# A change to a kernel

A Trainium2 kernel in raw Bass. Each change is traced through the code before it is run; then its result is given, and at the end why.

## The inputs

From the reference program:

~~~python
kernel_name = 'mk_dlrm_tower_d1_rec_r8_1f33e9'
~~~

The reference program's inputs, by name, type and shape:

~~~text
dense_ctx: float32 [512, 16]
ids: int32 [512, 32]
tbl_0: float32 [1250, 16]
tbl_1: float32 [1250, 16]
tbl_2: float32 [1250, 16]
tbl_3: float32 [125000, 16]
tbl_4: float32 [1000, 16]
tbl_5: float32 [125000, 16]
tbl_6: float32 [1000, 16]
tbl_7: float32 [1000, 16]
tbl_8: float32 [1250, 16]
tbl_9: float32 [1000, 16]
tbl_10: float32 [1000, 16]
tbl_11: float32 [125000, 16]
tbl_12: float32 [12500, 16]
tbl_13: float32 [125000, 16]
tbl_14: float32 [1000, 16]
tbl_15: float32 [1000, 16]
tbl_16: float32 [12500, 16]
tbl_17: float32 [1250, 16]
tbl_18: float32 [1250, 16]
tbl_19: float32 [1250, 16]
tbl_20: float32 [1000, 16]
tbl_21: float32 [12500, 16]
tbl_22: float32 [12500, 16]
tbl_23: float32 [1250, 16]
tbl_24: float32 [125000, 16]
tbl_25: float32 [12500, 16]
tbl_26: float32 [125000, 16]
tbl_27: float32 [1250, 16]
tbl_28: float32 [1250, 16]
tbl_29: float32 [12500, 16]
tbl_30: float32 [1250, 16]
tbl_31: float32 [1250, 16]
W_top1: float32 [208, 512]
b_top1: float32 [512]
W_top2: float32 [512, 256]
b_top2: float32 [256]
W_top3: float32 [256, 1]
L0_rec_W0: float32 [32, 32, 64]
L0_rec_W1: float32 [32, 64, 64]
L0_rec_W2: float32 [32, 64, 64]
~~~

## The kernel

This version passes the check below. Parts that the changes do not touch are left out, as marked.

~~~python
from contextlib import ExitStack
import concourse.bass as bass
from concourse import mybir
F32 = mybir.dt.float32
I32 = mybir.dt.int32
ALU = mybir.AluOpType
ACT = mybir.ActivationFunctionType
AX_X = mybir.AxisListType.X
P = 128
BATCH, FIELDS, DIM, HID = 512, 32, 16, 64
CHUNK = 32
N = CHUNK * DIM
PAIR = 2 * N
PAIRS = BATCH // (2 * CHUNK)
STREAMS = 2
MREP = 4
HROWS = P // MREP
TILES = FIELDS // MREP
HHALF = HID // HROWS
L0TILES = FIELDS // 2 // MREP
QUART = 4
GATHERS = 2 * CHUNK // QUART
F_TOP1, F_TOP2 = 512, 256
BLOCKS = [(pair, half * N, N, half * GATHERS // 2, GATHERS // 2) for pair in range(2) for half in range(2)]
BLOCKS += [(pair, 0, PAIR, 0, GATHERS) for pair in range(2, PAIRS)]
LAST = len(BLOCKS) - 1
def stream(b):
    return BLOCKS[b][0] % STREAMS
def blocks_before(b):
    return [a for a in range(b) if BLOCKS[a][0] == BLOCKS[b][0] - STREAMS]
def turn(b):
    return sum(1 for a in range(b) if stream(a) == stream(b))
BEGUN = [(0, 0), (1, 0), (0, 1), (2, 0), (1, 1), (0, 2), (2, 1), (1, 2), (0, 3), (2, 2), (1, 3), (0, 4),
         (2, 3), (0, 5), (1, 4), (1, 5), (0, 6), (2, 4), (2, 5), (0, 7), (1, 6), (1, 7), (2, 6), (0, 8),
         (2, 7), (0, 9), (1, 8), (1, 9), (2, 8), (2, 9)]
INSIDE = {}
DIRECT = (0, 1, 2, 3)
SPREAD = [(1, 0), (2, 0), (1, 1), (2, 1), (1, 2), (2, 2), (1, 3), (2, 3), (1, 7)]
POOL_TILES = {(1, 0): 0, (2, 0): 0, (1, 1): 0, (2, 1): 0, (1, 2): 0, (2, 2): 4, (1, 3): 0, (2, 3): 4,
              (1, 4): 4, (1, 5): 4, (2, 4): 2, (2, 5): 4, (1, 6): 4, (1, 7): 4, (2, 6): 5, (2, 7): 6,
              (1, 8): 6, (1, 9): 6, (2, 8): 4, (2, 9): 3}
FIRST_GATHERS = 27
GATHERS_IN = {(2, 2): (43, 0, 0, 1), (0, 4): (12,), (2, 3): (0, 1, 0, 0), (1, 4): (4, 2, 1, 0),
              (1, 5): (1, 1, 0, 2), (0, 6): (3,), (2, 4): (1, 1), (2, 5): (5, 2, 3, 1), (0, 7): (5,),
              (1, 6): (3, 1, 2, 1), (1, 7): (0, 4, 0, 0), (2, 6): (1, 0, 0, 0, 0)}
SPLIT = {8: (3, 3, 2), 7: (3, 2, 2), 6: (3, 3), 5: (3, 2), 4: (2, 2), 3: (3,), 2: (2,)}
SPLIT_LAST = (2, 2, 1)
VTILES = 9
WARMING = 30
PRING = 4
FRING = 3
RRING = 3
GRING = 4
IN_FLIGHT = 3
IN_FLIGHT_DIRECT = 6
LOADS = [('scratch', 0), ('fields', 0), ('scratch', 1), ('fields', 1), ('scratch', 2), ('fields', 2), ('scratch', 3), ('fields', 3), ('scratch', 4), ('operands', 4), ('scratch', 5), ('operands', 5), ('fields', 4), ('fields', 5), ('scratch', 6), ('operands', 6), ('scratch', 7), ('operands', 7), ('fields', 6), ('fields', 7), ('scratch', 8), ('operands', 8), ('scratch', 9), ('operands', 9), ('fields', 8), ('fields', 9)]
def fields_order(b):
    return range(TILES) if not POOL_TILES[(1, b)] else [0, 1, 6, 2, 3, 7, 4, 5]
# ... lines 59 to 71 left out
def pool_units(step):
    layer, b = step
    if layer == 0:
        return [(0, L0TILES)] if b not in DIRECT else []
    return [(1, t) for t in range(TILES - POOL_TILES[step], TILES)]
# ... lines 77 to 90 left out
def vector_program():
    program = []
    for step in BEGUN:
        mine = [(step, u) for u in range(len(vector_units(step)))]
        if step in INSIDE:
            at = next(i for i, (outer, u) in enumerate(program)
                      if outer == BEGUN[BEGUN.index(step) - 1] and u == INSIDE[step])
            program[at:at] = mine
        else:
            program += mine
    return program
# ... lines 102 to 121 left out
VECTOR = vector_program()
def vectors_to(step):
    return max(i for i, (of, _) in enumerate(VECTOR) if of == step) + 1
def source(step):
    return step[0] - 1, step[1]
def spread_from_gathered(step):
    return step[0] == 0 and step[1] in DIRECT
OWN, ACROSS = -1, L0TILES
DIRECT_FACTORS = [(OWN, 0), (1, 2), (3, ACROSS)]
def factor_entry(step, u):
    g, t, _ = vector_units(step)[u]
    if spread_from_gathered(step):
        g = next(e for e, held in enumerate(DIRECT_FACTORS) if t in held)
    return step, g
FACTORS = list(dict.fromkeys(factor_entry(step, u) for step, u in VECTOR))
FACTOR_USED = [max(i for i, (step, u) in enumerate(VECTOR)
                   if factor_entry(step, u) == entry) + 1
               for entry in FACTORS]
def factor_free(entry):
    e = FACTORS.index(entry)
    return FACTOR_USED[e - FRING] if e >= FRING else 0
def spread_after(step, g):
    if spread_from_gathered(step):
        return max(factor_free((step, g)), max(0, VECTOR.index((step, 0)) - 2))
    return max(factor_free((step, g)), min(vectors_to(source(step)) + 1, VECTOR.index((step, 0))))
TENSOR = tensor_program()
ORDER = sorted(BEGUN, key=lambda step: max(i for i, (of, who, u) in enumerate(TENSOR) if of == step))
POOLS = [(step, u) for step in BEGUN for u in range(len(pool_units(step)))]
POOLS_USED = [(step, u) for step, who, u in TENSOR if who == "p"]
assert VECTOR == [(step, u) for step, who, u in TENSOR if who == "v"]
assert sorted(POOLS) == sorted(POOLS_USED)
def pools_to(step):
    return max([i + 1 for i, (of, _) in enumerate(POOLS) if of == step], default=0)
def pools_used_to(step):
    return max([i + 1 for i, (of, _) in enumerate(POOLS_USED) if of == step], default=0)
SPREADS = [(step, g) for step, who, g in TENSOR if who == "spread"]
WAVES = [(step, g) for step, who, g in TENSOR if who == "wave"]
COPIED = [step for step in BEGUN if step in SPREAD and pool_units(step)]
def places():
    at, out = 0, []
    for step, u in VECTOR:
        nt = vector_units(step)[u][2]
        if at + nt > VTILES:
            at = 0
        over = [j for j, (first, tiles, _) in enumerate(out) if first < at + nt and at < first + tiles]
        out.append((at, nt, over[-1] + 1 if over else 0))
        at += nt
    return out
PLACES = places()
PLANE = [entry for entry in POOLS if entry[0][0]]
PRODUCT_USED = [POOLS_USED.index(entry) + 1 for entry in PLANE]
COLUMNS = [0]
for _step, _u in VECTOR:
    COLUMNS.append(COLUMNS[-1] + vector_units(_step)[_u][2] * BLOCKS[_step[1]][2])
def sum_places():
    places, due = {}, list(ORDER)
    for i in range(len(VECTOR)):
        while due and vectors_to(due[0]) <= i + 1 and COLUMNS[i + 1] - COLUMNS[vectors_to(due[0])] >= 6 * PAIR:
            places.setdefault(i, []).append(due.pop(0))
    return places, due
SUMS_AFTER, SUMS_LAST = sum_places()
RELU_LAG, SPREAD_LAG, RELAY_LAG, OWN_LEAD = PAIR, PAIR, 9 * PAIR, 2 * PAIR
def scalar_program():
    due = []
    for step in BEGUN:
        due.append((COLUMNS[vectors_to(step)] + RELU_LAG, "relu", step, 0))
        for g in range(HHALF if step[0] else 1):
# ... lines 189 to 194 left out
            elif step[0]:
                due.append((max(free, COLUMNS[vectors_to(source(step))] + RELAY_LAG), "put", step, g))
            else:
                first = COLUMNS[VECTOR.index((step, 0))]
                due.append((max(free, first - OWN_LEAD), "put", step, g))
    puts, late = sorted((item for item in due if item[1] != "relu"), key=lambda item: FACTORS.index(item[2:])), 0
    for k, (at, *work) in enumerate(puts):
        late = max(late, at)
        puts[k] = (late, *work)
    due = [item for item in due if item[1] == "relu"] + puts
    return [work for _, *work in sorted(due, key=lambda item: item[0])]
SCALAR = scalar_program()
PUT = [(step, g) for what, step, g in SCALAR if what == "put"]
assert [step for what, step, g in SCALAR if what == "relu"] == ORDER
assert [step for what, step, g in SCALAR if what == "copy"] == COPIED
def cin_dlrm(nc, table, ids, first_row, unit, turned, across, w0a, w0b, w0c, w1, w2, wt1, bt1, wt2, bt2, wt3, dense, out):
    with ExitStack() as ctx:
        def sb(name, shape, dt=F32):
            return ctx.enter_context(nc.sbuf_tensor(name, shape, dt))
        def ps(name, shape):
            return ctx.enter_context(nc.psum_tensor(name, shape, F32))
        def sem(name):
            return ctx.enter_context(nc.semaphore(name))
        fields_dram = [nc.dram_tensor(f"fields{b}", (2 * FIELDS, block[2]), F32).ap()
                       for b, block in enumerate(BLOCKS)]
        ids_sb = sb("ids_sb", [P, PAIRS * GATHERS], I32)
        first_sb = sb("first_sb", [P, 1], I32)
        index = sb("index", [P, PAIRS * GATHERS], I32)
        gathered = sb("gathered", [P, GRING, GATHERS, DIM])
        own = [sb(f"own{s}", [P, PAIR]) for s in range(STREAMS)]
        rotated = [sb(f"rotated{s}", [P, L0TILES, PAIR]) for s in range(STREAMS)]
# ... lines 226 to 229 left out
        vz = sb("vz", [P, VTILES, PAIR])
# ... lines 231 to 234 left out
        across_sb = sb("across_sb", [P, P])
        w0c_sb = sb("w0c_sb", [P, QUART, HID])
        w_sb = [sb("w0_sb", [P, L0TILES, HID]),
                sb("w1_sb", [P, HHALF * TILES, HID]), sb("w2_sb", [P, HHALF * TILES, HID])]
        feats = [sb(f"feats{layer}", [P, PAIRS, CHUNK]) for layer in range(3)]
        wt3_sb = sb("wt3_sb", [P, F_TOP2 // P])
        bt1_sb = sb("bt1_sb", [P, F_TOP1 // P])
        bt2_sb = sb("bt2_sb", [P, F_TOP2 // P])
        w0a_sb = vz[:, 0, 0:L0TILES * HID]
        w0b_sb = vz[:, 1, 0:L0TILES * HID]
        wt1_sb = rotated[0][:, 0, 0:F_TOP1]
        wt1d_sb = rotated[0][:, 0, F_TOP1:2 * F_TOP1]
        wt2_sb = rotated[0][:, 1, :].rearrange("p (m n) -> p m n", n=F_TOP2)
        stack01 = rotated[0][:, 2, 0:BATCH]
        stack2 = rotated[0][:, 2, BATCH:2 * BATCH]
        top1 = vz[:, 0:2, :].rearrange("p a (m n) -> p (a m) n", n=BATCH)
        top2 = vz[:, 2, :].rearrange("p (m n) -> p m n", n=BATCH)
        y_sb = vz[0:1, 3, 0:BATCH]
        factor = [ps(f"factor{n}", [P, 2, N]) for n in range(FRING)]
        acc = ps("acc", [P, 2, N])
        ids_in = sem("ids_in")
        index_ready = sem("index_ready")
        rows_in = [sem(f"rows_in{b}") for b in range(len(BLOCKS))]
        scratch_in = [[sem(f"scratch_in{s}_{c}") for c in range(2)] for s in range(STREAMS)]
        own_in = [sem(f"own_in{s}") for s in range(STREAMS)]
        rotated_in = [[sem(f"rotated_in{s}_{t}") for t in range(L0TILES)] for s in range(STREAMS)]
        opposite_in = [sem(f"opposite_in{s}") for s in range(STREAMS)]
        fields_in = [[sem(f"fields_in{s}_{t}") for t in range(TILES)] for s in range(STREAMS)]
        w0_in, w0_ready, w1_in, w2_in = sem("w0_in"), sem("w0_ready"), sem("w1_in"), sem("w2_in")
        unit_in = sem("unit_in")
        wave_done, own_copied = sem("wave_done"), sem("own_copied")
        top_in, stack01_in, stack2_in = sem("top_in"), sem("stack01_in"), sem("stack2_in")
        factor_put, factor_spread, hidden_copied = sem("factor_put"), sem("factor_spread"), sem("hidden_copied")
        vz_ready, vz_used = sem("vz_ready"), sem("vz_used")
        pz_ready, pz_used = sem("pz_ready"), sem("pz_used")
        relu_done, sums_done = sem("relu_done"), sem("sums_done")
        relayed = [[sem(f"relayed{s}_{g}") for g in range(HHALF)] for s in range(STREAMS)]
        top1_ps, top1_done = sem("top1_ps"), sem("top1_done")
        top2_ps, top2_done = sem("top2_ps"), sem("top2_done")
        y_ps, y_done, out_done = sem("y_ps"), sem("y_done"), sem("out_done")
        def factor_of(step, g):
            half = BLOCKS[step[1]][2] // 2
            return factor[FACTORS.index((step, g)) % FRING][:, :, 0:half]
        def acc_of(step, ab):
            return acc[ab * HID:(ab + 1) * HID, ORDER.index(step) % 2, 0:BLOCKS[step[1]][2] // 2]
        def relu_of(step):
            return relu_out[ORDER.index(step) % RRING][:, 0:BLOCKS[step[1]][2] // 2]
        def hidden_of(step, g):
            _, col, cols, _, _ = BLOCKS[step[1]]
            return hidden[stream(step[1])][:, g, col:col + cols]
        def slot_of(step, held):
            g = next(e for e, of in enumerate(DIRECT_FACTORS) if held in of)
            half = BLOCKS[step[1]][2] // 2
            at = DIRECT_FACTORS[g].index(held) * half
            return factor[FACTORS.index((step, g)) % FRING][:, :, at:at + half]
        def quarter_rows(b):
            pair, _, _, first, rows = BLOCKS[b]
            return gathered[:, pair % GRING, first:first + rows, :].rearrange("p b d -> p (b d)")
        def operands_in(b):
            return 16 * sum(1 for a in range(b + 1) if a not in DIRECT and stream(a) == stream(b))
        def landed(b):
            return 16 * (turn(b) + 1)
        def relay_count(step):
            return 32 * sum(1 for of in BEGUN[:BEGUN.index(step) + 1] if of not in SPREAD and of[0]
                            and stream(of[1]) == stream(step[1]))
        def pools_read(step):
            return max([pools_to(of) for of in BEGUN[:BEGUN.index(step)]
                        if of[0] and pool_units(of) and stream(of[1]) == stream(step[1])], default=0)
        def top1_bank(m):
            return factor[m // 2][:, m % 2, :]
        def top2_bank(m):
            return factor[2][:, m, :]
        block = ctx.enter_context(nc.Block())
        @block.sync
        def _(sp):
            sp.dma_start(ids_sb[:, :], ids).then_inc(ids_in, 16)
            sp.dma_start(first_sb[:, :], first_row).then_inc(ids_in, 16)
            sp.dma_start(unit_sb[:, :], unit).then_inc(unit_in, 16)
            sp.dma_start(turned_sb[:, :, :], turned).then_inc(unit_in, 16)
            sp.dma_start(across_sb[:, :], across).then_inc(unit_in, 16)
            sp.dma_start(w0a_sb, w0a).then_inc(w0_in, 16)
            sp.dma_start(w0b_sb, w0b).then_inc(w0_in, 16)
            sp.dma_start(w0c_sb[:, :, :], w0c).then_inc(w0_in, 16)
            sp.dma_start(w_sb[1][:, :, :], w1).then_inc(w1_in, 16)
            sp.dma_start(w_sb[2][:, :, :], w2).then_inc(w2_in, 16)
            sp.dma_start(wt3_sb[:, :], wt3).then_inc(top_in, 16)
            sp.dma_start(bt1_sb[:, :], bt1).then_inc(top_in, 16)
            sp.dma_start(bt2_sb[:, :], bt2).then_inc(top_in, 16)
            def scratch(b):
                pair, _, _, first, rows = BLOCKS[b]
                sp.wait_ge(rows_in[b], 16 * rows)
                for c in range(1 if b in DIRECT else 2):
                    copy = fields_dram[b][c * FIELDS:(c + 1) * FIELDS, :]
                    sp.dma_start(copy.rearrange("m (q x) -> q m x", q=QUART),
                                 quarter_rows(b)) \
                      .then_inc(scratch_in[stream(b)][c], 16)
            def layer0_operands(b):
# ... lines 332 to 347 left out
                for t in range(L0TILES):
                    turned = bass.AP(span.tensor, span.offset + MREP * t * cols,
                                     [[cols, FIELDS], [cols, MREP], [1, cols]])
                    if len(sent) >= IN_FLIGHT:
                        sp.wait_ge(sent[-IN_FLIGHT], operands_in(b))
                    sp.dma_start(rotated[s][:, t, col:col + cols], turned).then_inc(rotated_in[s][t], 16)
                    sent.append(rotated_in[s][t])
            def field_tiles(b):
                _, col, cols, _, _ = BLOCKS[b]
                span, s = fields_dram[b], stream(b)
                for a in blocks_before(b):
                    sp.wait_ge(vz_ready, vectors_to((2, a)))
                    if pool_units((2, a)):
                        sp.wait_ge(pz_ready, pools_to((2, a)))
                if b in DIRECT:
                    sp.wait_ge(scratch_in[s][0], landed(b))
                order = fields_order(b)
                flying = IN_FLIGHT_DIRECT if b in DIRECT else IN_FLIGHT
                for k, t in enumerate(order):
                    each = bass.AP(span.tensor, span.offset + MREP * t * cols,
                                   [[0, HROWS], [cols, MREP], [1, cols]])
                    if b - 1 in DIRECT and stream(b - 1) == s:
                        sp.wait_ge(fields_in[s][t], landed(b - 1))
                    if k >= flying:
                        sp.wait_ge(fields_in[s][order[k - flying]], landed(b))
                    sp.dma_start(fields[s][:, t, col:col + cols], each).then_inc(fields_in[s][t], 16)
            for what, b in LOADS:
                if what == "scratch":
                    scratch(b)
                elif what == "operands":
                    layer0_operands(b)
                else:
                    field_tiles(b)
            sp.wait_ge(vz_ready, vectors_to((0, LAST - 1)))
            sp.dma_start(wt1_sb, wt1[0:2 * HID, :]).then_inc(top_in, 16)
            sp.dma_start(wt1d_sb[0:HID + DIM, :], wt1[2 * HID:3 * HID + DIM, :]).then_inc(top_in, 16)
            sp.dma_start(stack2[HID:HID + DIM, :], dense).then_inc(top_in, 16)
            sp.dma_start(wt2_sb, wt2.rearrange("(m p) n -> p m n", p=P)).then_inc(top_in, 16)
            half_cols = BATCH // 2
            for layer in range(2):
                sp.wait_ge(sums_done, ORDER.index((layer, LAST)) + 1)
                for ab in range(2):
                    sp.dma_start(stack01[layer * HID:(layer + 1) * HID, ab * half_cols:(ab + 1) * half_cols],
                                 feats[layer][ab * HID:(ab + 1) * HID, :, :].rearrange("p c j -> p (c j)")) \
                      .then_inc(stack01_in, 16)
            sp.wait_ge(sums_done, len(ORDER))
            for ab in range(2):
                sp.dma_start(stack2[0:HID, ab * half_cols:(ab + 1) * half_cols],
                             feats[2][ab * HID:(ab + 1) * HID, :, :].rearrange("p c j -> p (c j)")) \
                  .then_inc(stack2_in, 16)
        @block.gpsimd
        def _(pool):
            def gather(i):
                pair, j = divmod(i, GATHERS)
                b = next(b for b, (of, _, _, first, rows) in enumerate(BLOCKS)
                         if of == pair and first <= j < first + rows)
                if j == 0 and pair >= GRING:
                    before = max(a for a in range(len(BLOCKS)) if BLOCKS[a][0] == pair - GRING)
                    for a in range(before):
                        if BLOCKS[a][0] == pair - GRING:
                            pool.wait_ge(vz_ready, vectors_to((0, a)))
                    pool.wait_ge(scratch_in[stream(before)][0], landed(before))
                    if before in DIRECT:
                        pool.wait_ge(vz_ready, vectors_to((0, before)))
                    else:
                        pool.wait_ge(scratch_in[stream(before)][1], operands_in(before))
                        pool.wait_ge(pz_ready, pools_to((0, before)))
                nc.gpsimd.indirect_dma_start(
                    gathered[:, pair % GRING, j, :], None, table,
                    bass.IndirectOffsetOnAxis(ap=index[:, i:i + 1], axis=0)).then_inc(rows_in[b], 16)
            def opposite_product(step):
                _, col, cols, _, _ = BLOCKS[step[1]]
                s, quarter = stream(step[1]), cols // QUART
                pool.wait_ge(opposite_in[s], operands_in(step[1]))
                if step[1] - 1 not in DIRECT:
                    pool.wait_ge(pz_used, pools_used_to((0, step[1] - 1)))
                nc.gpsimd.tensor_tensor(oz[:, 0:quarter], quarter_rows(step[1]), opposite[s][:, :],
                                        ALU.mult).then_inc(pz_ready, 1)
            def product(step, u):
                _, col, cols, _, _ = BLOCKS[step[1]]
                s = stream(step[1])
                g, t = pool_units(step)[u]
                if step[0] == 1:
                    pool.wait_ge(fields_in[s][t], landed(step[1]))
                if u == 0 and step in SPREAD:
                    pool.wait_ge(hidden_copied, COPIED.index(step) + 1)
                elif u == 0:
                    pool.wait_ge(relayed[s][g], relay_count(step))
                at = PLANE.index((step, u))
                if at >= PRING:
                    pool.wait_ge(pz_used, PRODUCT_USED[at - PRING])
                nc.gpsimd.tensor_tensor(pz[:, at % PRING, 0:cols], fields[s][:, t, col:col + cols],
                                        hidden_of(step, g), ALU.mult).then_inc(pz_ready, 1)
            pool.wait_ge(ids_in, 32)
            nc.gpsimd.tensor_tensor(index[:, :], ids_sb[:, :], first_sb[:, :].broadcast_to([P, PAIRS * GATHERS]),
                                    ALU.add).then_inc(index_ready, 1)
            pool.wait_ge(index_ready, 1)
            for i in range(FIRST_GATHERS):
                gather(i)
            sent = FIRST_GATHERS
            for step, u in POOLS:
                if step in GATHERS_IN:
                    for i in range(sent, sent + GATHERS_IN[step][u]):
                        gather(i)
                    sent += GATHERS_IN[step][u]
                if step[0] == 0:
                    opposite_product(step)
                else:
                    product(step, u)
            assert sent == PAIRS * GATHERS, sent
        @block.vector
        def _(dve):
            dve.wait_ge(w0_in, 48)
            nc.vector.tensor_tensor(w_sb[0][:, :, :].rearrange("p t k -> p (t k)"), w0a_sb, w0b_sb,
                                    ALU.add).then_inc(w0_ready, 1)
            def product(i):
                step, u = VECTOR[i]
# ... lines 465 to 469 left out
                if free:
                    dve.wait_ge(vz_used, free)
                if spread_from_gathered(step):
                    direct_product(step, t, nt, at)
                    return
                if step in SPREAD:
                    dve.wait_ge(factor_spread, SPREADS.index((step, g)) + 1)
                    if g == 1 and step in COPIED:
                        dve.wait_ge(hidden_copied, COPIED.index(step) + 1)
                else:
                    dve.wait_ge(factor_put, PUT.index((step, g)) + 1)
                for tile in range(t, t + nt):
                    if layer == 0:
                        dve.wait_ge(rotated_in[s][tile], operands_in(b))
                    elif layer == 1 and g == 0:
                        dve.wait_ge(fields_in[s][tile], landed(b))
                src = fields[s] if layer else rotated[s]
                half = cols // 2
# ... lines 488 to 491 left out
            def direct_product(step, t, nt, at):
                _, col, cols, _, _ = BLOCKS[step[1]]
                half, quarter = cols // 2, cols // QUART
                dve.wait_ge(factor_spread, SPREADS.index(factor_entry(step, vector_units(step).index((0, t, nt)))) + 1)
                if t == ACROSS:
                    nc.vector.tensor_tensor(vz[:, at, 0:quarter], quarter_rows(step[1]),
                                            slot_of(step, t)[:, 0, 0:quarter], ALU.mult).then_inc(vz_ready, 1)
                    return
                dve.wait_ge(own_copied, DIRECT.index(step[1]) + 1)
                whole = own[stream(step[1])][:, col:col + cols].rearrange("p (a n) -> p a n", n=half)
                if nt == 1:
# ... lines 503 to 509 left out
            def dim_sums(step):
                layer, b = step
                pair, col, cols, _, _ = BLOCKS[b]
                first, count = col // DIM // 2, cols // DIM // 2
                dve.wait_ge(relu_done, ORDER.index(step) + 1)
                nc.vector.tensor_reduce(feats[layer][:, pair, first:first + count],
                                        relu_of(step).rearrange("p (b d) -> p b d", d=DIM),
                                        op=ALU.add, axis=AX_X).then_inc(sums_done, 1)
            for i in range(len(VECTOR)):
                product(i)
                for done in SUMS_AFTER.get(i, []):
                    dim_sums(done)
            for done in SUMS_LAST:
                dim_sums(done)
        @block.scalar
        def _(act):
            def put_factor(step, g):
                _, col, cols, _, _ = BLOCKS[step[1]]
                s = stream(step[1])
                if factor_free((step, g)):
                    act.wait_ge(vz_ready, factor_free((step, g)))
                if step[0] == 0:
                    act.wait_ge(own_in[s], operands_in(step[1]))
                    src = own[s][:, col:col + cols]
                else:
                    act.wait_ge(relayed[s][g], relay_count(step))
                    src = hidden_of(step, g)
                nc.scalar.activation(factor_of(step, g), src.rearrange("p (a n) -> p a n", a=2),
                                     ACT.Copy).then_inc(factor_put, 1)
            def copy_own(step):
                _, col, cols, _, _ = BLOCKS[step[1]]
                act.wait_ge(factor_spread, SPREADS.index((step, 0)) + 1)
                nc.scalar.activation(own[stream(step[1])][:, col:col + cols].rearrange("p (a n) -> p a n", a=2),
                                     slot_of(step, OWN), ACT.Copy).then_inc(own_copied, 1)
            def copy_hidden(step, g):
                act.wait_ge(factor_spread, SPREADS.index((step, g)) + 1)
                if pools_read(step):
                    act.wait_ge(pz_ready, pools_read(step))
                nc.scalar.activation(hidden_of(step, g).rearrange("p (a n) -> p a n", a=2), factor_of(step, g),
                                     ACT.Copy).then_inc(hidden_copied, 1)
            def relu(step):
                n = ORDER.index(step)
                act.wait_ge(vz_used, vectors_to(step))
                if pool_units(step):
                    act.wait_ge(pz_used, pools_used_to(step))
                if n >= RRING:
                    layer, b = before = ORDER[n - RRING]
                    act.wait_ge(sums_done, n - RRING + 1)
                    if (layer + 1, b) in SPREAD:
                        act.wait_ge(factor_spread, SPREADS.index(((layer + 1, b), 1)) + 1)
                    elif layer < 2:
                        for g in range(HHALF):
                            act.wait_ge(relayed[stream(b)][g], relay_count((layer + 1, b)))
                half = BLOCKS[step[1]][2] // 2
                nc.scalar.activation(relu_of(step), acc[:, n % 2, 0:half], ACT.Relu).then_inc(relu_done, 1)
            def relay(step):
                _, col, cols, _, _ = BLOCKS[step[1]]
                s = stream(step[1])
                act.wait_ge(relu_done, ORDER.index(step) + 1)
                if pools_read((step[0] + 1, step[1])):
                    act.wait_ge(pz_ready, pools_read((step[0] + 1, step[1])))
                for g in range(HHALF):
                    for ab in range(2):
                        row, at = ab * HID + g * HROWS, col + ab * cols // 2
                        act.dma_start(hidden[s][:, g, at:at + cols // 2],
                                      relu_of(step)[row:row + HROWS, None, :]
                                      .broadcast_to([HROWS, MREP, cols // 2])).then_inc(relayed[s][g], 16)
            for what, step, g in SCALAR:
                if what == "put":
                    put_factor(step, g)
                elif what == "own":
                    copy_own(step)
                elif what == "copy":
                    copy_hidden(step, g)
                else:
                    relu(step)
                    if step[0] < 2 and (step[0] + 1, step[1]) not in SPREAD:
                        relay(step)
            act.wait_ge(top_in, 112)
            for m in range(F_TOP1 // P):
                act.wait_ge(top1_ps, m + 1)
                nc.scalar.activation(top1[:, m, :], top1_bank(m),
                                     ACT.Relu, bias=bt1_sb[:, m:m + 1]).then_inc(top1_done, 1)
            for m in range(F_TOP2 // P):
                act.wait_ge(top2_ps, m + 1)
                nc.scalar.activation(top2[:, m, :], top2_bank(m), ACT.Relu,
                                     bias=bt2_sb[:, m:m + 1]).then_inc(top2_done, 1)
            act.wait_ge(y_ps, 1)
            nc.scalar.activation(y_sb, acc[0:1, 0, :], ACT.Copy).then_inc(y_done, 1)
            act.wait_ge(y_done, 1)
            for ab in range(2):
                act.dma_start(out.rearrange("(c a j) o -> o a c j", a=2, j=CHUNK)[:, ab, :, :],
                              y_sb[:, ab * (BATCH // 2):(ab + 1) * (BATCH // 2)]
                              .rearrange("o (c j) -> o c j", j=CHUNK)).then_inc(out_done, 16)
            act.wait_ge(out_done, 32)
        @block.tensor
        def _(pe):
            def spread(step, g):
                before, half = source(step), BLOCKS[step[1]][2] // 2
                pe.wait_ge(relu_done, ORDER.index(before) + 1)
                if factor_free((step, g)):
                    pe.wait_ge(vz_ready, factor_free((step, g)))
                for ab in range(2):
                    row = ab * HID + g * HROWS
                    last = nc.tensor.matmul(factor_of(step, g)[:, ab, :], unit_sb[row:row + HROWS, :],
                                            relu_of(before)[row:row + HROWS, :], start=True, stop=True)
                last.then_inc(factor_spread, 1)
            def spread_gathered(step, g, wave):
                b = step[1]
                rows, quarter = quarter_rows(b), BLOCKS[b][2] // QUART
                if wave:
                    pe.wait_ge(wave_done, WAVES.index((step, g)) + 1)
                else:
                    pe.wait_ge(rows_in[b], 16 * BLOCKS[b][4])
                    if factor_free((step, g)):
                        pe.wait_ge(vz_ready, factor_free((step, g)))
                for held in DIRECT_FACTORS[g]:
                    if held == ACROSS:
# ... lines 628 to 634 left out
                if wave and ACROSS in DIRECT_FACTORS[g]:
                    last = nc.tensor.matmul(slot_of(step, ACROSS)[:, 0, 0:quarter], across_sb[:, :], rows,
                                            start=True, stop=True)
                last.then_inc(factor_spread if wave else wave_done, 1)
            def contract(step, who, u, start, stop):
                layer, b = step
                cols = BLOCKS[b][2]
                half, quarter = cols // 2, cols // QUART
                if start and ORDER.index(step) >= 2:
                    pe.wait_ge(relu_done, ORDER.index(step) - 1)
                if who == "v":
                    g, t, nt = vector_units(step)[u]
                    i = VECTOR.index((step, u))
                    pe.wait_ge(vz_ready, i + 1)
                    at = PLACES[i][0]
                    pieces = [(g * TILES + t + j, vz[:, at + j, 0:cols]) for j in range(nt)]
                    quarters = vz[:, at, 0:quarter]
                else:
                    g, t = pool_units(step)[u]
                    pe.wait_ge(pz_ready, POOLS.index((step, u)) + 1)
                    pieces = [(g * TILES + t, pz[:, PLANE.index((step, u)) % PRING, 0:cols])] if layer else []
                    quarters = oz[:, 0:quarter]
                if layer == 0 and t == L0TILES:
                    pieces = []
                    for q in (0, 2, 1, 3):
                        part = slice(q % 2 * quarter, (q % 2 + 1) * quarter)
                        last = nc.tensor.matmul(acc_of(step, q // 2)[:, part], w0c_sb[:, q, :], quarters,
                                                start=False, stop=q % 2 == 1)
                for j, (kt, z) in enumerate(pieces):
                    for ab in range(2):
                        last = nc.tensor.matmul(acc_of(step, ab), w_sb[layer][:, kt, :],
                                                z[:, ab * half:(ab + 1) * half],
                                                start=start and j == 0, stop=stop and j == len(pieces) - 1)
                last.then_inc(vz_used if who == "v" else pz_used, 1)
            pe.wait_ge(unit_in, 48)
            for _ in range(WARMING):
                nc.tensor.matmul(acc[:, 1, 0:P], unit_sb[:, :], unit_sb[:, :], start=True, stop=True)
            pe.wait_ge(w0_ready, 1)
            pe.wait_ge(w1_in, 16)
            pe.wait_ge(w2_in, 16)
            for at, (step, who, u) in enumerate(TENSOR):
                if who == "wave" or who == "spread" and spread_from_gathered(step):
                    spread_gathered(step, u, 0 if who == "wave" else 1)
                elif who == "spread":
                    spread(step, u)
                else:
                    mine = [k for k, item in enumerate(TENSOR) if item[0] == step and item[1] in ("v", "p")]
                    contract(step, who, u, at == mine[0], at == mine[-1])
            pe.wait_ge(top_in, 112)
            pe.wait_ge(stack01_in, 64)
            pe.wait_ge(vz_ready, len(VECTOR))
            for m in range(F_TOP1 // P):
                nc.tensor.matmul(top1_bank(m), wt1_sb[:, m * P:(m + 1) * P], stack01, start=True, stop=False)
            pe.wait_ge(stack2_in, 32)
            for m in range(F_TOP1 // P):
                nc.tensor.matmul(top1_bank(m), wt1d_sb[0:HID + DIM, m * P:(m + 1) * P], stack2[0:HID + DIM, :],
                                 start=False, stop=True).then_inc(top1_ps, 1)
            for m in range(F_TOP2 // P):
                for j in range(F_TOP1 // P):
                    if m == 0:
                        pe.wait_ge(top1_done, j + 1)
                    last = nc.tensor.matmul(top2_bank(m), wt2_sb[:, j, m * P:(m + 1) * P],
                                            top1[:, j, :], start=j == 0, stop=j == F_TOP1 // P - 1)
                last.then_inc(top2_ps, 1)
            for m in range(F_TOP2 // P):
                pe.wait_ge(top2_done, m + 1)
                last = nc.tensor.matmul(acc[0:1, 0, :], wt3_sb[:, m:m + 1], top2[:, m, :],
                                        start=m == 0, stop=m == F_TOP2 // P - 1)
            last.then_inc(y_ps, 1)
def kernel(**inputs):
    import numpy as np
    import concourse.bacc as bacc
    from concourse.bass_utils import run_bass_kernel_spmd
    tables = [inputs[f"tbl_{f}"] for f in range(FIELDS)]
    first = np.cumsum([0] + [t.shape[0] for t in tables[:-1]])
    table = np.concatenate([np.asarray(t) for t in tables], axis=0)
    ids = np.array(inputs["ids"]).reshape(PAIRS, QUART, GATHERS, FIELDS)
    for pair in {BLOCKS[b][0] for b in DIRECT}:
        ids[pair] = (ids[pair].reshape(2, 2, 2, GATHERS // 2, FIELDS).transpose(0, 2, 1, 3, 4)
                     .reshape(ids[pair].shape))
    ids = np.ascontiguousarray(ids.transpose(1, 3, 0, 2).reshape(P, PAIRS * GATHERS))
    first_row = np.ascontiguousarray(np.tile(first.astype(np.int32), QUART)[:, None])
    w0 = np.asarray(inputs["L0_rec_W0"])
    w0a = np.zeros((FIELDS, MREP, L0TILES, HID), w0.dtype)
    w0b = np.zeros((FIELDS, MREP, L0TILES, HID), w0.dtype)
    h = np.arange(FIELDS)
    for r in range(FIELDS // 2):
        w0a[:, r % MREP, r // MREP] = w0[h, (h + r) % FIELDS]
        if r:
            w0b[:, r % MREP, r // MREP] = w0[(h + r) % FIELDS, h]
    w0c = np.zeros((QUART, FIELDS, QUART, HID), w0.dtype)
    for i in range(QUART):
        w0c[i, :, i] = w0[h, (h + FIELDS // 2) % FIELDS]
    unit = np.zeros((HHALF * 2, HROWS, HROWS, MREP), np.float32)
    unit[:, np.arange(HROWS), np.arange(HROWS)] = 1
    turned = np.zeros((QUART, FIELDS, L0TILES, FIELDS, MREP), np.float32)
    across = np.zeros((QUART, FIELDS, QUART, FIELDS), np.float32)
    for r in range(FIELDS // 2):
        turned[:, (h + r) % FIELDS, r // MREP, h, r % MREP] = 1
    for i in range(QUART):
        across[i, (h + FIELDS // 2) % FIELDS, i, h] = 1
    def upper(w):
        w = np.asarray(w).reshape(TILES, MREP, HHALF, HROWS, HID).transpose(3, 1, 2, 0, 4)
        return np.ascontiguousarray(w.reshape(P, HHALF * TILES, HID))
    def columns(v, tiles):
        return np.ascontiguousarray(np.asarray(v).reshape(tiles, P).T)
    dense = np.asarray(inputs["dense_ctx"]).reshape(PAIRS, 2, CHUNK, DIM).transpose(3, 1, 0, 2)
    arrays = {
        "table": table, "ids": ids, "first_row": first_row, "unit": unit.reshape(P, P),
        "turned": turned.reshape(P, L0TILES, P), "across": across.reshape(P, P),
        "w0a": w0a.reshape(P, -1), "w0b": w0b.reshape(P, -1),
        "w0c": w0c.reshape(P, QUART, HID),
        "w1": upper(inputs["L0_rec_W1"]), "w2": upper(inputs["L0_rec_W2"]),
        "wt1": np.asarray(inputs["W_top1"]), "bt1": columns(inputs["b_top1"], F_TOP1 // P),
        "wt2": np.asarray(inputs["W_top2"]), "bt2": columns(inputs["b_top2"], F_TOP2 // P),
        "wt3": columns(inputs["W_top3"], F_TOP2 // P),
        "dense": np.ascontiguousarray(dense.reshape(DIM, BATCH)),
    }
    nc = bacc.Bacc("TRN2", target_bir_lowering=False, num_devices=1)
    arrays = {f"in_{k}": np.ascontiguousarray(v) for k, v in arrays.items()}
    args = [nc.dram_tensor(k, v.shape, mybir.dt.from_np(v.dtype), kind="ExternalInput").ap()
            for k, v in arrays.items()]
    out = nc.dram_tensor("out_y", (BATCH, 1), F32, kind="ExternalOutput").ap()
    cin_dlrm(nc, *args, out)
    r = run_bass_kernel_spmd(nc, [arrays], core_ids=[0])
    return r.results[0]["out_y"]
~~~

## The check

Each version is built for the chip and then run in the instruction-level simulator with its race detector on. The run must end, and the outputs must be finite and agree with the reference within bounds. A version can fail by a data race, a semaphore race, a deadlock, NaN or inf, wrong values, a read of memory that it has not written, or a refusal by the build. The simulator fills memory that was never written with NaN and refuses most reads of bytes that still belong to an earlier tile.

## Change 1, to the kernel above

~~~diff
--- before.py
+++ after.py
@@ -21,6 +21,7 @@
 QUART = 4
 GATHERS = 2 * CHUNK // QUART
 F_TOP1, F_TOP2 = 512, 256
+TOP_LOADS = 9 * 16
 BLOCKS = [(pair, half * N, N, half * GATHERS // 2, GATHERS // 2) for pair in range(2) for half in range(2)]
 BLOCKS += [(pair, 0, PAIR, 0, GATHERS) for pair in range(2, PAIRS)]
 LAST = len(BLOCKS) - 1
@@ -207,7 +208,8 @@
 PUT = [(step, g) for what, step, g in SCALAR if what == "put"]
 assert [step for what, step, g in SCALAR if what == "relu"] == ORDER
 assert [step for what, step, g in SCALAR if what == "copy"] == COPIED
-def cin_dlrm(nc, table, ids, first_row, unit, turned, across, w0a, w0b, w0c, w1, w2, wt1, bt1, wt2, bt2, wt3, dense, out):
+def cin_dlrm(nc, table, ids, first_row, unit, turned, across, w0a, w0b, w0c, w1, w2, wt1, bt1, wt2,
+             bt2, wt3, wt1_dense, dense, out):
     with ExitStack() as ctx:
         def sb(name, shape, dt=F32):
             return ctx.enter_context(nc.sbuf_tensor(name, shape, dt))
@@ -243,13 +245,14 @@
         w0a_sb = vz[:, 0, 0:L0TILES * HID]
         w0b_sb = vz[:, 1, 0:L0TILES * HID]
         wt1_sb = rotated[0][:, 0, 0:F_TOP1]
-        wt1d_sb = rotated[0][:, 0, F_TOP1:2 * F_TOP1]
+        wt1c_sb = rotated[0][:, 0, F_TOP1:2 * F_TOP1]
         wt2_sb = rotated[0][:, 1, :].rearrange("p (m n) -> p m n", n=F_TOP2)
         stack01 = rotated[0][:, 2, 0:BATCH]
-        stack2 = rotated[0][:, 2, BATCH:2 * BATCH]
+        dense_sb = rotated[0][:, 2, BATCH:2 * BATCH]
+        wt1_dense_sb = rotated[0][:, 3, 0:P]
         top1 = vz[:, 0:2, :].rearrange("p a (m n) -> p (a m) n", n=BATCH)
         top2 = vz[:, 2, :].rearrange("p (m n) -> p m n", n=BATCH)
-        y_sb = vz[0:1, 3, 0:BATCH]
+        y_sb = vz[:, 3, 0:P]
         factor = [ps(f"factor{n}", [P, 2, N]) for n in range(FRING)]
         acc = ps("acc", [P, 2, N])
         ids_in = sem("ids_in")
@@ -263,14 +266,15 @@
         w0_in, w0_ready, w1_in, w2_in = sem("w0_in"), sem("w0_ready"), sem("w1_in"), sem("w2_in")
         unit_in = sem("unit_in")
         wave_done, own_copied = sem("wave_done"), sem("own_copied")
-        top_in, stack01_in, stack2_in = sem("top_in"), sem("stack01_in"), sem("stack2_in")
+        top_in, stack01_in = sem("top_in"), sem("stack01_in")
         factor_put, factor_spread, hidden_copied = sem("factor_put"), sem("factor_spread"), sem("hidden_copied")
         vz_ready, vz_used = sem("vz_ready"), sem("vz_used")
         pz_ready, pz_used = sem("pz_ready"), sem("pz_used")
         relu_done, sums_done = sem("relu_done"), sem("sums_done")
         relayed = [[sem(f"relayed{s}_{g}") for g in range(HHALF)] for s in range(STREAMS)]
-        top1_ps, top1_done = sem("top1_ps"), sem("top1_done")
-        top2_ps, top2_done = sem("top2_ps"), sem("top2_done")
+        top1_wave, top1_ps = sem("top1_wave"), sem("top1_ps")
+        top1_done = [sem(f"top1_done{m}") for m in range(F_TOP1 // P)]
+        top2_ps, top2_done = sem("top2_ps"), [sem(f"top2_done{h}") for h in range(2)]
         y_ps, y_done, out_done = sem("y_ps"), sem("y_done"), sem("out_done")
         def factor_of(step, g):
             half = BLOCKS[step[1]][2] // 2
@@ -300,10 +304,12 @@
         def pools_read(step):
             return max([pools_to(of) for of in BEGUN[:BEGUN.index(step)]
                         if of[0] and pool_units(of) and stream(of[1]) == stream(step[1])], default=0)
+        def half_batch(h):
+            return slice(h * (BATCH // 2), (h + 1) * (BATCH // 2))
         def top1_bank(m):
             return factor[m // 2][:, m % 2, :]
-        def top2_bank(m):
-            return factor[2][:, m, :]
+        def top2_bank(m, h):
+            return acc[:, 1, half_batch(0)] if (m, h) == (1, 1) else factor[2][:, m, half_batch(h)]
         block = ctx.enter_context(nc.Block())
         @block.sync
         def _(sp):
@@ -380,8 +386,10 @@
                     field_tiles(b)
             sp.wait_ge(vz_ready, vectors_to((0, LAST - 1)))
             sp.dma_start(wt1_sb, wt1[0:2 * HID, :]).then_inc(top_in, 16)
-            sp.dma_start(wt1d_sb[0:HID + DIM, :], wt1[2 * HID:3 * HID + DIM, :]).then_inc(top_in, 16)
-            sp.dma_start(stack2[HID:HID + DIM, :], dense).then_inc(top_in, 16)
+            for ab in range(2):
+                sp.dma_start(wt1c_sb[ab * HID:(ab + 1) * HID, :], wt1[2 * HID:3 * HID, :]).then_inc(top_in, 16)
+            sp.dma_start(dense_sb, dense).then_inc(top_in, 16)
+            sp.dma_start(wt1_dense_sb, wt1_dense).then_inc(top_in, 16)
             sp.dma_start(wt2_sb, wt2.rearrange("(m p) n -> p m n", p=P)).then_inc(top_in, 16)
             half_cols = BATCH // 2
             for layer in range(2):
@@ -390,11 +398,10 @@
                     sp.dma_start(stack01[layer * HID:(layer + 1) * HID, ab * half_cols:(ab + 1) * half_cols],
                                  feats[layer][ab * HID:(ab + 1) * HID, :, :].rearrange("p c j -> p (c j)")) \
                       .then_inc(stack01_in, 16)
-            sp.wait_ge(sums_done, len(ORDER))
-            for ab in range(2):
-                sp.dma_start(stack2[0:HID, ab * half_cols:(ab + 1) * half_cols],
-                             feats[2][ab * HID:(ab + 1) * HID, :, :].rearrange("p c j -> p (c j)")) \
-                  .then_inc(stack2_in, 16)
+            sp.wait_ge(y_done, 1)
+            sp.dma_start(out.rearrange("(h c a j) o -> a h (o c) j", h=2, a=2, j=CHUNK), y_sb[0::HROWS, :]) \
+              .then_inc(out_done, 16)
+            sp.wait_ge(out_done, 16)
         @block.gpsimd
         def _(pool):
             def gather(i):
@@ -521,6 +528,16 @@
                     dim_sums(done)
             for done in SUMS_LAST:
                 dim_sums(done)
+            dve.wait_ge(top_in, TOP_LOADS)
+            for m in range(1, F_TOP1 // P, 2):
+                dve.wait_ge(top1_ps, m + 1)
+                nc.vector.tensor_scalar(top1[:, m, :], top1_bank(m), bt1_sb[:, m:m + 1], 0.0,
+                                        op0=ALU.add, op1=ALU.max).then_inc(top1_done[m], 1)
+            dve.wait_ge(top2_ps, 3)
+            nc.vector.tensor_scalar(top2[:, 1, half_batch(1)], top2_bank(1, 1), bt2_sb[:, 1:2], 0.0,
+                                    op0=ALU.add, op1=ALU.max).then_inc(top2_done[1], 1)
+            dve.wait_ge(y_ps, 1)
+            nc.vector.tensor_copy(y_sb, acc[:, 0, 0:P]).then_inc(y_done, 1)
         @block.scalar
         def _(act):
             def put_factor(step, g):
@@ -585,23 +602,15 @@
                     relu(step)
                     if step[0] < 2 and (step[0] + 1, step[1]) not in SPREAD:
                         relay(step)
-            act.wait_ge(top_in, 112)
-            for m in range(F_TOP1 // P):
-                act.wait_ge(top1_ps, m + 1)
+            act.wait_ge(top_in, TOP_LOADS)
+            for m in range(0, F_TOP1 // P, 2):
+                act.wait_ge(top1_ps, m + 2)
                 nc.scalar.activation(top1[:, m, :], top1_bank(m),
-                                     ACT.Relu, bias=bt1_sb[:, m:m + 1]).then_inc(top1_done, 1)
-            for m in range(F_TOP2 // P):
+                                     ACT.Relu, bias=bt1_sb[:, m:m + 1]).then_inc(top1_done[m], 1)
+            for m, h in ((0, 0), (0, 1), (1, 0)):
                 act.wait_ge(top2_ps, m + 1)
-                nc.scalar.activation(top2[:, m, :], top2_bank(m), ACT.Relu,
-                                     bias=bt2_sb[:, m:m + 1]).then_inc(top2_done, 1)
-            act.wait_ge(y_ps, 1)
-            nc.scalar.activation(y_sb, acc[0:1, 0, :], ACT.Copy).then_inc(y_done, 1)
-            act.wait_ge(y_done, 1)
-            for ab in range(2):
-                act.dma_start(out.rearrange("(c a j) o -> o a c j", a=2, j=CHUNK)[:, ab, :, :],
-                              y_sb[:, ab * (BATCH // 2):(ab + 1) * (BATCH // 2)]
-                              .rearrange("o (c j) -> o c j", j=CHUNK)).then_inc(out_done, 16)
-            act.wait_ge(out_done, 32)
+                nc.scalar.activation(top2[:, m, half_batch(h)], top2_bank(m, h),
+                                     ACT.Relu, bias=bt2_sb[:, m:m + 1]).then_inc(top2_done[h], 1)
         @block.tensor
         def _(pe):
             def spread(step, g):
@@ -666,6 +675,11 @@
                                                 z[:, ab * half:(ab + 1) * half],
                                                 start=start and j == 0, stop=stop and j == len(pieces) - 1)
                 last.then_inc(vz_used if who == "v" else pz_used, 1)
+            def top1_half(m, ab):
+                row = slice(ab * HID, (ab + 1) * HID)
+                sums = feats[2][row, :, :].rearrange("p c j -> p (c j)")
+                return nc.tensor.matmul(top1_bank(m)[:, half_batch(ab)], wt1c_sb[row, m * P:(m + 1) * P], sums,
+                                        start=False, stop=(m + ab) % 2 == 1)
             pe.wait_ge(unit_in, 48)
             for _ in range(WARMING):
                 nc.tensor.matmul(acc[:, 1, 0:P], unit_sb[:, :], unit_sb[:, :], start=True, stop=True)
@@ -680,26 +694,42 @@
                 else:
                     mine = [k for k, item in enumerate(TENSOR) if item[0] == step and item[1] in ("v", "p")]
                     contract(step, who, u, at == mine[0], at == mine[-1])
-            pe.wait_ge(top_in, 112)
+            pe.wait_ge(top_in, TOP_LOADS)
             pe.wait_ge(stack01_in, 64)
             pe.wait_ge(vz_ready, len(VECTOR))
             for m in range(F_TOP1 // P):
                 nc.tensor.matmul(top1_bank(m), wt1_sb[:, m * P:(m + 1) * P], stack01, start=True, stop=False)
-            pe.wait_ge(stack2_in, 32)
             for m in range(F_TOP1 // P):
-                nc.tensor.matmul(top1_bank(m), wt1d_sb[0:HID + DIM, m * P:(m + 1) * P], stack2[0:HID + DIM, :],
-                                 start=False, stop=True).then_inc(top1_ps, 1)
+                row = slice(m * HROWS, (m + 1) * HROWS)
+                nc.tensor.matmul(top1_bank(m), wt1_dense_sb[row, :], dense_sb[row, :], start=False, stop=False)
+            pe.wait_ge(sums_done, len(ORDER))
+            for m in range(0, F_TOP1 // P, 2):
+                for ab in range(2):
+                    top1_half(m + ab, ab).then_inc(top1_wave, 1)
+            for m in range(0, F_TOP1 // P, 2):
+                pe.wait_ge(top1_wave, m + 2)
+                for ab in range(2):
+                    top1_half(m + 1 - ab, ab).then_inc(top1_ps, 1)
+            for j in range(0, F_TOP1 // P, 2):
+                for k in range(j, j + 2):
+                    pe.wait_ge(top1_done[k], 1)
+                    last = nc.tensor.matmul(factor[2][:, 0, :], wt2_sb[:, k, 0:P], top1[:, k, :],
+                                            start=k == 0, stop=k == F_TOP1 // P - 1)
+                if j:
+                    last.then_inc(top2_ps, 1)
+                for h in range(2):
+                    for k in range(j, j + 2):
+                        last = nc.tensor.matmul(top2_bank(1, h), wt2_sb[:, k, P:2 * P], top1[:, k, half_batch(h)],
+                                                start=k == 0, stop=k == F_TOP1 // P - 1)
+                    if j:
+                        last.then_inc(top2_ps, 1)
             for m in range(F_TOP2 // P):
-                for j in range(F_TOP1 // P):
-                    if m == 0:
-                        pe.wait_ge(top1_done, j + 1)
-                    last = nc.tensor.matmul(top2_bank(m), wt2_sb[:, j, m * P:(m + 1) * P],
-                                            top1[:, j, :], start=j == 0, stop=j == F_TOP1 // P - 1)
-                last.then_inc(top2_ps, 1)
-            for m in range(F_TOP2 // P):
-                pe.wait_ge(top2_done, m + 1)
-                last = nc.tensor.matmul(acc[0:1, 0, :], wt3_sb[:, m:m + 1], top2[:, m, :],
-                                        start=m == 0, stop=m == F_TOP2 // P - 1)
+                for n in range(BATCH // P):
+                    if n % 2 == 0:
+                        pe.wait_ge(top2_done[n // 2], m + 1)
+                    last = nc.tensor.matmul(acc[n * HROWS:n * HROWS + 1, 0, 0:P], wt3_sb[:, m:m + 1],
+                                            top2[:, m, n * P:(n + 1) * P],
+                                            start=m == 0, stop=m == F_TOP2 // P - 1)
             last.then_inc(y_ps, 1)
 def kernel(**inputs):
     import numpy as np
@@ -738,7 +768,11 @@
         return np.ascontiguousarray(w.reshape(P, HHALF * TILES, HID))
     def columns(v, tiles):
         return np.ascontiguousarray(np.asarray(v).reshape(tiles, P).T)
-    dense = np.asarray(inputs["dense_ctx"]).reshape(PAIRS, 2, CHUNK, DIM).transpose(3, 1, 0, 2)
+    dense = np.zeros((P // HROWS, HROWS, BATCH), np.float32)
+    dense[:, :DIM] = (np.asarray(inputs["dense_ctx"]).reshape(PAIRS, 2, CHUNK, DIM).transpose(3, 1, 0, 2)
+                      .reshape(DIM, BATCH))
+    wt1_dense = np.zeros((P // HROWS, HROWS, P), np.float32)
+    wt1_dense[:, :DIM] = np.asarray(inputs["W_top1"])[3 * HID:].reshape(DIM, F_TOP1 // P, P).transpose(1, 0, 2)
     arrays = {
         "table": table, "ids": ids, "first_row": first_row, "unit": unit.reshape(P, P),
         "turned": turned.reshape(P, L0TILES, P), "across": across.reshape(P, P),
@@ -748,7 +782,7 @@
         "wt1": np.asarray(inputs["W_top1"]), "bt1": columns(inputs["b_top1"], F_TOP1 // P),
         "wt2": np.asarray(inputs["W_top2"]), "bt2": columns(inputs["b_top2"], F_TOP2 // P),
         "wt3": columns(inputs["W_top3"], F_TOP2 // P),
-        "dense": np.ascontiguousarray(dense.reshape(DIM, BATCH)),
+        "wt1_dense": wt1_dense.reshape(P, P), "dense": dense.reshape(P, BATCH),
     }
     nc = bacc.Bacc("TRN2", target_bir_lowering=False, num_devices=1)
     arrays = {f"in_{k}": np.ascontiguousarray(v) for k, v in arrays.items()}
~~~

### Trace

1. The hunks, in the diff's order.
   - `TOP_LOADS = 9 * 16`, and a new argument `wt1_dense`.
   - Views: `wt1c_sb`, `dense_sb` and `wt1_dense_sb` in `rotated[0]` planes 0, 2 and 3; `y_sb` becomes `vz[:, 3, 0:P]`.
   - Semaphores: `stack2_in` goes; `top1_wave`, four `top1_done[m]` and two `top2_done[h]` come.
   - `top2_bank(m, h)`: (1,1) moves to `acc` bank 1.
   - sync: new tail loads; the `stack2` copies go; the output DMA arrives.
   - vector: odd top1 blocks, top2 (1,1), and the copy of y.
   - scalar: even top1 blocks and three top2 pieces.
   - tensor: row-tiled top1, split top2, column-tiled y.
   - host: padded `dense` and `wt1_dense`.

2. Load count. `wt3`, `bt1` and `bt2` give 3. Then `wt1_sb`, two `wt1c_sb`, `dense_sb`, `wt1_dense_sb` and `wt2_sb` give 6. 9 × 16 = 144 = `TOP_LOADS`, and tensor, vector and scalar all wait for the whole total, so no partial count of several DMAs is trusted.

3. Does plane 3 of `rotated[0]` exist, and is it free? `L0TILES` = 32/2/4 = 4, so index 3 is legal. The sync queue first waits `vz_ready` at `vectors_to((0, LAST - 1))`. `LAST` is 9; block 8 is pair 6, stream 0, the last user of `rotated[0]`. The vector reads follow `rotated_in` for their tiles, so old DMAs have landed too. `vector_units` is left out, but `pool_units` of layer 0 holds only tile `L0TILES`, which reads `opposite`. The wait covers the new plane as it covers the old three.

4. Host arrays. The dict order ends `wt3`, `wt1_dense`, `dense`, matching the signature. `W_top1[192:]` has 16 rows; group m holds columns m·128 to m·128+127, and the 16 padding rows are zeros on both sides. `wt1c_sb` carries rows 128 to 191 on both halves, matching `feats[2]` rows ab·64. The sum is the same layer as before.

5. top1 flags and counts. Every bank m gets `start=True` over 512 columns, then the dense product with K = 32 rows from 32m, `start=False`. Wave 1 issues (0,0), (1,1), (2,0), (3,1): (m+ab) is even, so no stop; `top1_wave` reaches 4. Wave 2 issues (1,0), (0,1), (3,0), (2,1), with stop, and `top1_ps` reaches 1 to 4. Scalar m=0 waits 2 and m=2 waits 4; vector m=1 waits 2 and m=3 waits 4. Blocks 0 and 1 are both complete at 2, blocks 2 and 3 at 4.

6. Could different row tiles write one bank together? Wave 1 puts (0,0) and (1,1) in different banks, and before wave 2 `pe.wait_ge(top1_wave, m + 2)` makes the first half of each bank complete. Dense m=1 uses row strip 32 to 63 in bank 1, and (1,1) uses 64 to 127 there. Between them stand dense 2 and 3, which use strips 64 to 127; dense 1 has 32 rows and (1,1) has 64, so the two are not row tiles of one tiling mode, the case for which the Trainium skill reports a collision. Case (2,0), with 64 rows against dense 2's 32 in the same bank, is likewise not in one tiling mode with it. Nothing collides here.

7. `feats[2]` is now read directly by tensor. `pe.wait_ge(sums_done, len(ORDER))` precedes `top1_half`, and all 30 `dim_sums` increments come from vector alone. That also proves `relu_done` for order 28 and 29, freeing both `acc` banks for the new writes.

8. top2 banks. (0,·) is `factor[2]` bank 0, (1,0) is bank 1, (1,1) is `acc` bank 1: three separate banks, so each `start=k == 0` clears only its own bits. While scalar reads bank 0, tensor may fill bank 1 and `acc` 1; no bank is shared. The old readers of `factor[2]` are behind `vz_ready` total and the contracts' `pz_ready`. Increments of `top2_ps`, at j=2 only: bank 0 gives 1, h=0 gives 2, h=1 gives 3. Scalar waits 1, 1, 2; vector waits 3. Right.

9. `top1_done[k]` has one increment each and a wait of 1 each: no ambiguity. `top1` and `top2` live in `vz` planes 0 to 2, whose readers were contracts completed before `top1_ps`.

10. `top2_done`, by hand. Scalar increments `top2_done[h]` for (0,0), (0,1), (1,0): index 0, 1, 0. Vector increments index 1 after (1,1): `.then_inc(top2_done[1], 1)`. Tensor does `pe.wait_ge(top2_done[n // 2], m + 1)`:
    - index 0: m=0 needs 1, m=1 needs 2; both increments are scalar's, in queue order.
    - index 1: m=0, n=2 needs 1; increments are scalar's (0,1) and vector's (1,1).
    Which one meets the value 1? The wait is meant for scalar's, since the matmul reads `top2[:, 0, 256:384]`.

11. Is vector's (1,1) ordered after scalar's (0,1)? Vector waits `top2_ps` ≥ 3, which comes from tensor matmuls that wait only for `top1_done`. Those say nothing of scalar's (0,0) or (0,1), both of which start after `top2_ps` ≥ 1. Vector's last preceding waits are `top1_ps` and `top_in`. No chain joins them: scalar may still be at (0,1) when vector finishes (1,1), raises the semaphore to 1, and tensor reads the unwritten half of `top2` plane 0. On likely timing scalar comes first, two 256-column activations against four fp32 matmuls, but no semaphore enforces that. The wait of 1 can be met by either of two unordered increments from different engines. The finding is a semaphore race.

12. y. Each matmul writes one row at partitions 0, 32, 64, 96 of `acc` bank 0, columns 0 to 127; these are legal column positions and separate quadrants, so the four groups' `start` flags do not disturb each other. The copy reads all 128 partitions; other rows hold finite sums from earlier contracts. `y_ps` is incremented by the last matmul.

13. Output. Column = a·256 + pair·32 + j, so row n = 2a + h with h = pair // 4, and `a h (o c) j` walks 4 × 128 elements in the same order. Shapes differ, but `scratch` likewise pairs [4, 32, x] with [128, x]. The source steps 32 partitions in dim 0; the Trainium skill states the one-row step only for compute engines. `y_done` and `out_done` of 16 have one increment each.

14. Weighing. Counts, banks, spans and values of the rest close. The semaphore race in steps 10 and 11 holds for the program as written, whichever engine happens to win; the data race on `top2` plane 0 is its consequence, possible only when vector wins. The forecast is a report of a semaphore race on `top2_done[1]`; the remaining doubt is whether the detector objects when scalar arrives first.

Verdict before the run: it fails with a semaphore race (chance of passing: 12 in 100).

### Result

The version failed with a semaphore race.

~~~text
SemaphoreRace: DVE (I-1520) increments semaphore 174:top2_done1 from 1 to 2 and is not ordered after PE (I-3097)'s wait for it >= 1, which can be met by Activation (I-1834) (incremented it to 1) and also by this update: on hardware the wait may pass after either.
~~~

## Trying a fix

Step 11 found it: semaphore 174 is `top2_done[1]`; Activation (I-1834) and DVE (I-1520) are its two unordered increments, and PE (I-3097) waits for 1. Each piece needs its own semaphore; a DVE wait on scalar's piece would needlessly serialize the split.

~~~diff
--- before.py
+++ after.py
@@ -275,5 +275,6 @@
         top1_wave, top1_ps = sem("top1_wave"), sem("top1_ps")
         top1_done = [sem(f"top1_done{m}") for m in range(F_TOP1 // P)]
-        top2_ps, top2_done = sem("top2_ps"), [sem(f"top2_done{h}") for h in range(2)]
+        top2_ps = sem("top2_ps")
+        top2_done = [[sem(f"top2_done{m}_{h}") for h in range(2)] for m in range(F_TOP2 // P)]
         y_ps, y_done, out_done = sem("y_ps"), sem("y_done"), sem("out_done")
         def factor_of(step, g):
@@ -536,5 +537,5 @@
             dve.wait_ge(top2_ps, 3)
             nc.vector.tensor_scalar(top2[:, 1, half_batch(1)], top2_bank(1, 1), bt2_sb[:, 1:2], 0.0,
-                                    op0=ALU.add, op1=ALU.max).then_inc(top2_done[1], 1)
+                                    op0=ALU.add, op1=ALU.max).then_inc(top2_done[1][1], 1)
             dve.wait_ge(y_ps, 1)
             nc.vector.tensor_copy(y_sb, acc[:, 0, 0:P]).then_inc(y_done, 1)
@@ -611,5 +612,5 @@
                 act.wait_ge(top2_ps, m + 1)
                 nc.scalar.activation(top2[:, m, half_batch(h)], top2_bank(m, h),
-                                     ACT.Relu, bias=bt2_sb[:, m:m + 1]).then_inc(top2_done[h], 1)
+                                     ACT.Relu, bias=bt2_sb[:, m:m + 1]).then_inc(top2_done[m][h], 1)
         @block.tensor
         def _(pe):
@@ -727,5 +728,5 @@
                 for n in range(BATCH // P):
                     if n % 2 == 0:
-                        pe.wait_ge(top2_done[n // 2], m + 1)
+                        pe.wait_ge(top2_done[m][n // 2], 1)
                     last = nc.tensor.matmul(acc[n * HROWS:n * HROWS + 1, 0, 0:P], wt3_sb[:, m:m + 1],
                                             top2[:, m, n * P:(n + 1) * P],
~~~

Four semaphores now have one increment and one wait of 1 each, so every matmul on `top2` waits for exactly the piece it reads. Two more semaphores are needed than before; number 174 leaves room below 256. What the message may have hidden is the tail behind this wait: the copy of all 128 rows of `acc` bank 0 after `start` cleared written-bits there, and the strided output DMA. That is the main doubt. Chance of passing: 85 in 100.

The patched version passed the check.

The run confirms that the race on `top2_done` is gone and that no later fault in the tail, the forecast's main doubt, fails the check; the patched version was not run on a chip. The patch cures the fault: each piece has its own semaphore, with one increment and one wait of 1. It gives up no overlap and no part of the change, at the cost of two semaphores. The try's "Each piece needs its own semaphore" is too strict: by step 10, (0,0) and (1,0) are both scalar's, in queue order, and could have kept one; only (0,1) and (1,1) had to be parted.

## Why change 1 failed

A wait for a count tolerates a further increment if that increment is ordered after the wait, or after the increments that the wait counted; the message shows the first missing, and step 11 the second. Before the change only scalar incremented `top2_done`, in queue order. On a chip (not run) the Trainium skill has engines synchronize only through semaphores, and tensor's read of `top2[:, 0, 256:512]` had no other guard.

The trace in hindsight. The forecast was right, and by the real cause. The result settles step 14's doubt: the detector does object when scalar arrives first.

Step 5's flags and counts rest on printed lines; step 8's "old readers" lean in part on left-out lines of vector's products. Step 3 leans on left-out `vector_units`, and the patched version keeps that reuse of plane 3. Step 13's partition step passed the simulator in the patched version; it was not run on a chip.

To carry over. When a semaphore has increments from more than one source, as after a change that splits one engine's work between two, check for each wait on it whether every increment that the wait does not count is ordered after the wait or after the increments that it counts.
